# A change to a kernel

A Trainium2 kernel in raw Bass. Each change is traced through the code before it is run; then its result is given, and at the end why.

## The inputs

From the reference program:

~~~python
kernel_name = 'mk_lm_tower_d1_tok_ids512_r4_6e5a39'
~~~

The reference program's inputs, by name, type and shape:

~~~text
x: int32 [2, 1024]
mask_BS_i1_0: int32 [2, 1024]
itok_BS_0_999: int32 [2, 1024]
itok_BS_0_63: int32 [2, 1024]
mask_BS_i0_1: int32 [2, 1024]
mask_BS_b0_1: bool [2, 1024]
L0_tok_emb: float32 [128, 192]
L0_tok_Wq: float32 [2, 192, 192]
L0_tok_bq: float32 [2, 192]
L0_tok_Wk: float32 [2, 192, 192]
L0_tok_bk: float32 [2, 192]
L0_tok_Wv: float32 [2, 192, 192]
L0_tok_bv: float32 [2, 192]
L0_tok_Wo: float32 [2, 192, 192]
L0_tok_bo: float32 [2, 192]
L0_tok_W1: float32 [2, 768, 192]
L0_tok_b1: float32 [2, 768]
L0_tok_W2: float32 [2, 192, 768]
L0_tok_b2: float32 [2, 192]
L0_tok_g1: float32 [2, 192]
L0_tok_beta1: float32 [2, 192]
L0_tok_g2: float32 [2, 192]
L0_tok_beta2: float32 [2, 192]
L0_tok_gf: float32 [192]
L0_tok_betaf: float32 [192]
L0_tok_Wc: float32 [128, 192]
L0_tok_bc: float32 [128]
L0_attn_decay_logit: float32 [128]
L0_attn_W_out: float32 [128, 128]
L0_attn_b_out: float32 [128]
L0_attn_conv_w: float32 [128, 1, 5]
L0_attn_conv_b: float32 [128]
L0_attn_ln1_g: float32 [128]
L0_attn_ln1_b: float32 [128]
L0_attn_ln2_g: float32 [128]
L0_attn_ln2_b: float32 [128]
L0_attn_W1: float32 [256, 128]
L0_attn_b1: float32 [256]
L0_attn_W2: float32 [128, 256]
L0_attn_b2: float32 [128]
L0_ffn_Wg: float32 [128, 8]
L0_ffn_bg: float32 [8]
L0_ffn_W1: float32 [8, 128, 512]
L0_ffn_b1: float32 [8, 512]
L0_ffn_W2: float32 [8, 512, 128]
L0_ffn_b2: float32 [8, 128]
~~~

## The kernel

This version passes the check below. Parts that the changes do not touch are left out, as marked.

~~~python
from contextlib import ExitStack
import numpy as np
import concourse.bass as bass
from concourse import mybir
ALU = mybir.AluOpType
ACT = mybir.ActivationFunctionType
AX = mybir.AxisListType
F32 = mybir.dt.float32
BF16 = mybir.dt.bfloat16
F16 = mybir.dt.float16
I32 = mybir.dt.int32
U8 = mybir.dt.uint8
P = 128
B, T = 2, 1024
NB = T // P
CH = 512
NC = T // CH
BPC = CH // P
L, D, H, FF = 2, 192, 12, 768
DH = D // H
DLO, DHI = D // 2, D // 2
DM = 128
HID = 256
KC = 5
E, EH = 8, 512
EPS = 1e-5
BAND_OUT = -1e9
KB_HI, KB_LO = -9984.0, -16.0
Q_ROWS = ((0, 16, 32), (48, 64), (80,))
K_ROWS = ((0, 48, 80), (16, 64), (32,))
NPIECE = 96
R_BIAS = 96
R_FULL = 98
R_MAX = 100
K_NAT = 100
K_ALL = 103
VW = 3 * DH + 1
HH = H // 2
LEAD = 24
PV_LAG = 4
NT = (B * T + E * (P - 1)) // P
REGION = B * T + P
ROWS = E * REGION
RW = 2 * DM + 2
NO_TOKEN = float(1 << 30)
XBUF, WBUF, OBUF = 4, 3, 4
WB = EH + EH // P + DM
RT_BASE = 0
RT_STARTS = RT_BASE + E
RT_TILE = RT_STARTS + B * NB
RT_E = RT_TILE + NT
RT_TOKEN = RT_E + E
RT_PREFER = RT_TOKEN + NB
RT_WIDTH = RT_PREFER + E
SHARE = 6
RING = 6
U = NB * H
ROW = U - LEAD
def window(n):
    return [m for m in (n - 1, n, n + 1) if 0 <= m < NB]
def program(nc, x, xcol, pad, emb, wqkv, wo, w1, w2, lnr, lnl, lnf, wc, ident, band, cols, decay, convw, wout, bo2,
            ln12, aw1, ab1, aw2, ab2, wg, bg, mwb, mw2, mb2, route, earlier, qrows, krows, out):
    with ExitStack() as ctx:
        def sb(name, shape, dt):
            return ctx.enter_context(nc.sbuf_tensor(name, shape, dt))
        work_sems = []
        def sem(name, work=True):
            s = ctx.enter_context(nc.semaphore(name))
            if work:
                work_sems.append(s)
            return s
        ps = [ctx.enter_context(nc.psum_tensor(f"bank{i}", [P, CH], F32)) for i in range(8)]
        psb = [p[:, :].bitcast(BF16) for p in ps]
        vst = sb("vst", [P, NB, H, VW], BF16)
# ... lines 75 to 95 left out
        idf = sb("idf", [P, P], F32)
        idb = sb("idb", [P, P], BF16)
# ... lines 98 to 102 left out
        onesb = sb("onesb", [P, P], BF16)
# ... lines 104 to 108 left out
        k0s = sb("k0s", [P, H], BF16)
        q0s = sb("q0s", [P, H, H], BF16)
        v0b = sb("v0b", [P, H, DH], F32)
        v0t = sb("v0t", [P, 2, H, DH], F32)
        nmx = sb("nmx", [P, 3, H], F32)
        nm = sb("nm", [P, H], F32)
        nmr = sb("nmr", [P, H], F32)
        mcat = sb("mcat", [P, 3, H], BF16)
        mtr = sb("mtr", [3 * H, 2, P], BF16)
        dg0 = sb("dg0", [P, 4, H], F32)
        eg = sb("eg", [P, 4, H], F32)
        pvt = sb("pvt", [P, 2, 4, HH, DH], F32)
        den = sb("den", [P, 2, 2, HH], F32)
        att = sb("att", [P, 2, D], F32)
# ... lines 123 to 154 left out
        before = sb("before", [P, P], BF16)
# ... lines 156 to 164 left out
        with ExitStack() as layers:
            def lsb(name, shape, dt):
                return layers.enter_context(nc.sbuf_tensor(name, shape, dt))
            stack = lsb("stack", [P, 2 * H, T], BF16)
            with ExitStack() as pieces:
                nat = pieces.enter_context(nc.sbuf_tensor("nat", [P, NB, 2 * H, NPIECE], BF16))
            p32 = lsb("p32", [P, RING, 3 * P], F32)
            p1 = lsb("p1", [P, RING, 3 * P], F16)
            p2 = lsb("p2", [P, RING, 3 * P], F16)
# ... lines 174 to 184 left out
        with ExitStack() as retention:
            def rsb(name, width):
                return retention.enter_context(nc.sbuf_tensor(name, [P, width], F32))[:, :]
# ... lines 188 to 199 left out
        xs = nc.dram_tensor("xs", [ROWS, RW], F32, kind="Internal").ap()
# ... lines 201 to 231 left out
        dve_own = sem("dve_own")
# ... lines 233 to 250 left out
        v0_ready = sem("v0_ready")
        nat_mm = sem("nat_mm")
        max_done = sem("max_done")
        sg_mm = sem("sg_mm")
        m_ready = sem("m_ready")
        mt_mm = sem("mt_mm")
        mt_copied = sem("mt_copied")
        m_in = [sem(f"m_in{i}") for i in range(2)]
        dg_ready = sem("dg_ready")
        eg_ready = sem("eg_ready")
# ... lines 261 to 266 left out
        pvg_ready = sem("pvg_ready")
        comb = sem("comb")
        at_mm = sem("at_mm")
        at_copied = sem("at_copied")
# ... lines 271 to 309 left out
        ROUNDS = 1 + L + 1
        class Link:
            def __init__(self, eng, own):
                self.eng, self.own, self.count = eng, own, 0
            def link(self, ins):
                self.count += 1
                ins.then_inc(self.own, 1)
                self.eng.wait_ge(self.own, self.count)
            def mark(self, ins):
                self.count += 1
                ins.then_inc(self.own, 1)
                return self.count
            def restart(self):
                self.count = 0
        class Stages:
            def __init__(self, eng):
                self.eng, self.count = eng, 0
            def meet(self):
                self.arrive()
                self.pass_()
            def arrive(self):
                self.count += 1
                self.eng.drain().then_inc(stage, 1)
            def pass_(self):
                self.eng.wait_ge(stage, 4 * self.count)
            def restart(self):
                self.count = 0
        def end_round(eng, r, clears=False):
            eng.drain().then_inc(arrive, 1)
            eng.wait_ge(arrive, 5 * r + 5)
            eng.sem_inc(spare, 1)
            if clears:
                eng.sem_clear(range(first, last + 1))
            eng.drain().then_inc(go, 1)
            eng.wait_ge(go, 5 * r + 5)
            eng.sem_inc(spare, 1)
        def blk(n, k=1):
            return slice(n * P, (n + k) * P)
        def nat_bank(v):
            return ps[v % 4] if v < LEAD else ps[v % 2]
        def half(b):
            return slice(b * HH, (b + 1) * HH)
# ... lines 352 to 358 left out
        ]
# ... lines 360 to 362 left out
        def _(sp):
            def load_qkv(l):
                w = wqkv[bass.ds(l, 1), :, :].rearrange("o k n -> (o k) n")
                sp.dma_start(wqa[:, :], w[0:DLO, :]).then_inc(wqkv_in, 16)
                sp.dma_start(wqb[0:DHI + 1, :], w[DLO:D + 1, :]).then_inc(wqkv_in, 16)
            def load_rest(l):
                o = wo[bass.ds(l, 1), :, :].rearrange("o k n -> (o k) n")
                a = w1[bass.ds(l, 1), :, :].rearrange("o k n -> (o k) n")
                b = w2[bass.ds(l, 1), :, :].rearrange("o k n -> (o k) n")
                r = lnr[bass.ds(l, 1), :, :].to_broadcast([P, 5, D])
                g = lnl[bass.ds(l, 1), :, :].rearrange("o k n -> (o k) n")
                for dst, src in ((woa[:, :], o[0:DLO, :]), (wob[0:DHI + 1, :], o[DLO:D + 1, :]),
                                 (w1a[:, :], a[0:DLO, :]), (w1b[0:DHI + 1, :], a[DLO:D + 1, :]),
                                 (w2s[:, :, :], b.rearrange("(j p) n -> p j n", p=P)),
                                 (lnrow[:, :, :], r),
                                 (lna[:, :], g[0:DLO, :]), (lnb[0:DHI, :], g[DLO:D, :])):
                    sp.dma_start(dst, src).then_inc(wrest_in, 16)
# ... lines 380 to 384 left out
            with sp.Fori(0, B) as b:
# ... lines 386 to 393 left out
                with sp.Fori(0, L) as l:
                    sp.dma_start(stack[R_BIAS:R_MAX, 0:H, :].rearrange("p h t -> p (h t)"), qrows).then_inc(rows_in, 16)
                    sp.dma_start(stack[R_MAX:K_ALL, H:2 * H, :].rearrange("p h t -> p (h t)"), krows).then_inc(rows_in, 16)
                    for h in range(H):
                        sp.dma_start(stack[R_BIAS:R_MAX, H + h, :], kbrow[0:1, :, :]).then_inc(kb_out, 16)
                    load_rest(l)
                    for n in range(NB):
                        sp.wait_ge(mt_copied, n + 1)
                        for i in range(3):
                            sp.dma_start(stack[R_MAX + i:R_MAX + i + 1, 0:H, blk(n)],
                                         mtr[i * H:(i + 1) * H, n % 2, :]).then_inc(m_in[n % 2], 16)
                    sp.wait_ge(m_in[0], 48 * NB // 2)
                    sp.wait_ge(m_in[1], 48 * NB // 2)
                    load_qkv(1 - l)
                    sp.wait_ge(wqkv_in, 32)
# ... lines 409 to 429 left out
        def _(pool):
# ... lines 431 to 445 left out
            def rstd_of(j):
                pool.wait_ge(y_stats, j + 1)
                nc.gpsimd.tensor_tensor(rstd[:, j % 4:j % 4 + 1], ve[:, j % 4:j % 4 + 1], colc[:, 3:4],
                                        ALU.pow).then_inc(y_rstd, 1)
            def rstd_of_half(j, w, c):
                cb = slice(c * BPC, (c + 1) * BPC)
                pool.wait_ge(c_stats, j + 1)
                ch.link(nc.gpsimd.tensor_tensor(cve[:, w, cb], cmv[:, w, cb, 1], epst[:, :].to_broadcast([P, BPC]), ALU.add))
                nc.gpsimd.tensor_tensor(crs[:, w, cb], cve[:, w, cb], colc[:, 3:4].to_broadcast([P, BPC]),
                                        ALU.pow).then_inc(c_rstd, 1)
            def residual(j):
                k, n = divmod(j, NB)
                pool.wait_ge(z_ready, j + 1)
                ch.link(nc.gpsimd.tensor_tensor(resid[:, n, :], zt[:, j % 4, :], lnrow[:, 2 * k, :], ALU.mult))
                nc.gpsimd.tensor_tensor(resid[:, n, :], resid[:, n, :], lnrow[:, 2 * k + 1, :],
                                        ALU.add).then_inc(resid_ready, 1)
            with pool.Fori(0, B) as b:
# ... lines 463 to 468 left out
                with pool.Fori(0, L) as l:
# ... lines 470 to 472 left out
                    for s in range(U + 18):
                        u = s - 1
                        if 0 <= u < U and u % SHARE != SHARE - 1:
                            pool.wait_ge(p1_ready, u + 1)
                            if u >= RING:
                                pool.wait_ge(pv_mm, u - RING + 1)
                            w = len(window(u // H)) * P
                            nc.gpsimd.tensor_tensor(p2[:, u % RING, 0:w], p32[:, u % RING, 0:w], p1[:, u % RING, 0:w],
                                                    ALU.subtract).then_inc(p2_pool, 1)
                        n, r = divmod(s, H)
                        for g, at in ((0, 4), (1, 10)):
                            if r == at and n < NB:
                                k = 2 * n + g
                                if g == 0:
                                    pool.wait_ge(eg_ready, n + 1)
                                if k == 0:
                                    pool.wait_ge(v0_ready, 1)
                                if k >= 2:
                                    pool.wait_ge(comb, k - 1)
                                nc.gpsimd.tensor_tensor(
                                    pvt[:, g, 0, :, :], v0b[:, half(g), :],
                                    eg[:, n % 4, half(g)].unsqueeze(2).to_broadcast([P, HH, DH]),
                                    ALU.mult).then_inc(pvg_ready, 1)
                    sg.meet()
                    pool.wait_ge(wrest_in, 128)
                    ch.link(nc.gpsimd.tensor_tensor(lnrow[:, 1, :], lnrow[:, 1, :], lnrow[:, 4, :], ALU.add))
                    for kind, j in SEQ_C:
# ... lines 500 to 535 left out
        def _(act):
            sg = Stages(act)
            for dst, src in consts[early:]:
                act.dma_start(dst, src).then_inc(const_in, 16)
            act.wait_ge(const_in, 16 * len(consts))
            nc.scalar.activation(idb[:, :], idf[:, :], ACT.Copy)
            nc.scalar.activation(bandb[:, :, :], bandf[:, :, :], ACT.Copy)
            act.drain().then_inc(setup, 1)
            act.wait_ge(setup, 5)
            def norm_out(j, k, dst, gb):
                act.wait_ge(z_mm, j + 1)
                bank = ps[4 + j % 2]
                for i, (d, (g, o)) in enumerate(zip(dst, gb)):
                    ins = nc.scalar.activation(d, bank[0:d.shape[0], i * P:(i + 1) * P], ACT.Identity, bias=o, scale=g)
                ins.then_inc(ln_out, 1)
            def norm_out_d(n):
                act.wait_ge(z_mm, NB + n + 1)
                nc.scalar.activation(xn[:, 2 + n * P:2 + (n + 1) * P], ps[4 + n % 2][:, 0:P], ACT.Identity,
                                     bias=l12[:, 1:2], scale=l12[:, 0:1]).then_inc(ln_out, 1)
            with act.Fori(0, B) as b:
# ... lines 556 to 560 left out
                with act.Fori(0, L) as l:
# ... lines 562 to 585 left out
                    for s in range(-LEAD, U + 18):
# ... lines 587 to 592 left out
                        if s == ROW + 19:
                            act.wait_ge(ft_mm, 1)
                            nc.scalar.activation(f1[:, :, :], ps[0][:, 0:NB * H].rearrange("p (n h) -> p n h", h=H),
                                                 ACT.Copy).then_inc(f1_ready, 1)
                        if s == U + 7:
                            act.wait_ge(oc_mm, 1)
                            nc.scalar.activation(ata[:, 0:1], ps[2][0:DLO, 0:1], ACT.Copy)
                            nc.scalar.activation(atb[0:DHI, 0:1], ps[2][0:DHI, 8:9], ACT.Copy).then_inc(oc_copied, 1)
                        for n in range(NB):
                            if s == H * n - 5:
                                act.wait_ge(mt_mm, n + 1)
                                if n >= 2:
                                    act.wait_ge(m_in[n % 2], 48 * (n // 2))
                                nc.scalar.activation(mtr[:, n % 2, :], psb[5][0:3 * H, 64:64 + P],
                                                     ACT.Copy).then_inc(mt_copied, 1)
                                act.wait_ge(dg_ready, n + 1)
                                nc.scalar.activation(eg[:, n % 4, :], dg0[:, n % 4, :], ACT.Exp).then_inc(eg_ready, 1)
                        if 0 <= s < U:
                            w = len(window(s // H)) * P
                            act.wait_ge(t_mm, s + 1)
                            if s >= RING:
                                act.wait_ge(pv_mm, s - RING + 1)
                            nc.scalar.activation(p32[:, s % RING, 0:w], ps[2 + s % 3][:, 0:w], ACT.Exp).then_inc(p32_ready, 1)
                            nc.scalar.activation(p1[:, s % RING, 0:w], ps[2 + s % 3][:, 0:w], ACT.Exp).then_inc(p1_ready, 1)
                        for n in range(NB):
                            if s == H * (n + 1) + 9 + 1:
                                act.wait_ge(at_mm, n + 1)
                                t0 = n == 0
                                nc.scalar.activation(ata[:, n * P + t0:(n + 1) * P], ps[5][0:DLO, P + t0:2 * P], ACT.Copy)
                                nc.scalar.activation(atb[0:DHI, n * P + t0:(n + 1) * P],
                                                     ps[5][0:DHI, 2 * P + t0:3 * P], ACT.Copy).then_inc(at_copied, 1)
                    sg.meet()
                    act.wait_ge(wrest_in, 128)
# ... lines 626 to 685 left out
        def _(dve):
# ... lines 687 to 694 left out
            def stats(j, src):
                ch.link(nc.vector.bn_stats(stt_[:, j % 4, :], src))
                ch.link(nc.vector.bn_aggr(mv[:, j % 4, :], stt_[:, j % 4, :]))
                nc.vector.tensor_scalar(ve[:, j % 4:j % 4 + 1], mv[:, j % 4, 1:2], EPS, None, ALU.add).then_inc(y_stats, 1)
            def normed(j, src, dst):
                dve.wait_ge(y_rstd, j + 1)
                return nc.vector.tensor_scalar(dst, src, mv[:, j % 4, 0:1], rstd[:, j % 4:j % 4 + 1],
                                               ALU.subtract, ALU.mult)
            def heads(t):
                return t.rearrange("p (h d) -> p h d", d=DH)
            with dve.Fori(0, B) as b:
# ... lines 706 to 716 left out
                with dve.Fori(0, L) as l:
# ... lines 718 to 752 left out
                    for s in range(-LEAD, U + 18):
                        v, u = s + LEAD, s - 1
                        if s == -LEAD + 2:
                            dve.wait_ge(v0_mm, 1)
                            for g in range(2):
                                pv = ps[6 + g][:, 0:HH * VW].rearrange("p (h w) -> p h w", w=VW)
                                ch.link(nc.vector.tensor_copy(v0t[:, 0, half(g), :], pv[:, :, 2 * DH:3 * DH]))
                                ch.link(nc.vector.tensor_tensor(v0t[:, 1, half(g), :], pv[:, :, DH:2 * DH],
                                                                v0t[:, 0, half(g), :], ALU.add))
                                ins = nc.vector.tensor_tensor(v0b[:, half(g), :], pv[:, :, 0:DH], v0t[:, 1, half(g), :],
                                                              ALU.add)
                            ins.then_inc(v0_ready, 1)
                        if s == ROW + 12:
                            dve.wait_ge(f_mm, 1)
# ... lines 767 to 788 left out
                        n, r = divmod(s + 10, H)
                        maximum = 0 <= n < NB and r <= 2
                        if maximum and r == 0:
                            dve.wait_ge(max_done, H * n + H)
                            dve.wait_ge(sg_mm, n + 1)
                            m_link = ch.mark(nc.vector.scalar_tensor_tensor(nm[:, :], ps[5][:, 0:H], -1.0, nmx[:, n % 3, :],
                                                                            ALU.mult, ALU.min))
                        if maximum and r == 1:
                            dve.wait_ge(dve_own, m_link)
                            m_link = ch.mark(nc.vector.tensor_tensor(nmr[:, :], nm[:, :], mcat[:, 0, :], ALU.subtract))
                        if maximum and r == 2:
                            dve.wait_ge(dve_own, m_link)
                            nc.vector.tensor_tensor(mcat[:, 2, :], nmr[:, :], mcat[:, 1, :], ALU.subtract)
                        cn, cr = divmod(s - 10, H)
                        g, cr = divmod(cr, 6)
                        combine = 0 <= cn < NB and cr <= 2
                        pv = ps[6 + g][:, 0:HH * VW].rearrange("p (h w) -> p h w", w=VW)
                        t = pvt[:, g, :, :, :]
                        if combine and cr == 0:
                            dve.wait_ge(pv_mm, H * cn + HH * (g + 1))
                            dve.wait_ge(pvg_ready, 2 * cn + g + 1)
                            nc.vector.tensor_tensor(den[:, g, 0, :], pv[:, :, 3 * DH], eg[:, cn % 4, half(g)], ALU.add)
                            c_link = ch.mark(nc.vector.tensor_tensor(t[:, 1, :, :], pv[:, :, 2 * DH:3 * DH], t[:, 0, :, :],
                                                                     ALU.add))
                        if combine and cr == 1:
                            dve.wait_ge(dve_own, c_link)
                            nc.vector.reciprocal(den[:, g, 1, :], den[:, g, 0, :])
                            c_link = ch.mark(nc.vector.tensor_tensor(t[:, 2, :, :], pv[:, :, DH:2 * DH], t[:, 1, :, :],
                                                                     ALU.add))
                        if combine and cr == 2:
                            dve.wait_ge(dve_own, c_link)
                            c_link = ch.mark(nc.vector.tensor_tensor(t[:, 3, :, :], pv[:, :, 0:DH], t[:, 2, :, :], ALU.add))
# ... lines 821 to 826 left out
                        if 0 <= u < U and u % SHARE == SHARE - 1:
# ... lines 828 to 831 left out
                            nc.vector.tensor_tensor(p2[:, u % RING, 0:w], p32[:, u % RING, 0:w], p1[:, u % RING, 0:w],
                                                    ALU.subtract).then_inc(p2_dve, 1)
                        if maximum and r == 0:
                            if n >= 1:
                                dve.wait_ge(mt_mm, n)
                            dve.wait_ge(dve_own, m_link)
                            m_link = ch.mark(nc.vector.tensor_copy(mcat[:, 0, :], nm[:, :]))
                        if maximum and r == 1:
                            dve.wait_ge(dve_own, m_link)
                            m_link = ch.mark(nc.vector.tensor_copy(mcat[:, 1, :], nmr[:, :]))
                        if maximum and r == 2:
                            nc.vector.tensor_tensor(dg0[:, n % 4, :], ps[5][:, 0:H], nm[:, :], ALU.add).then_inc(dg_ready, 1)
                        if combine and cr == 2:
                            dve.wait_ge(dve_own, c_link)
                            if cn >= 2 and g == 0:
                                dve.wait_ge(at_mm, cn - 1)
                            nc.vector.tensor_tensor(
                                heads(att[:, cn % 2, :])[:, half(g), :], t[:, 3, :, :],
                                den[:, g, 1, :].unsqueeze(2).to_broadcast([P, HH, DH]), ALU.mult).then_inc(comb, 1)
# ... lines 851 to 880 left out
                def half_stats(w, c, src):
                    for n in range(c * BPC, (c + 1) * BPC):
                        ins = nc.vector.bn_stats(cst[:, n, :], src[:, blk(n)])
                    ch.link(ins)
                    for n in range(c * BPC, (c + 1) * BPC):
                        ins = nc.vector.bn_aggr(cmv[:, w, n, :], cst[:, n, :])
                    ins.then_inc(c_stats, 1)
                def c_normed(w, n, src, dst):
                    return nc.vector.tensor_scalar(dst, src[:, blk(n)], cmv[:, w, n, 0:1], crs[:, w, n:n + 1],
                                                   ALU.subtract, ALU.mult)
# ... lines 891 to 938 left out
                def each(t):
                    return t.unsqueeze(1).to_broadcast([P, BPC, E])
# ... lines 941 to 977 left out
                def each_tile(t):
                    return t.unsqueeze(2).to_broadcast([P, NT, E])
                def each_e(t):
                    return t.unsqueeze(1).to_broadcast([P, NT, E])
# ... lines 982 to 1023 left out
        def _(pe):
# ... lines 1025 to 1029 left out
            def ln_transpose(j, zc, width):
                pe.wait_ge(z_ready, zc + 1)
                if zc >= 2:
                    pe.wait_ge(ln_out, zc - 1)
                bank = ps[4 + zc % 2]
                if width == D:
                    nc.tensor.transpose(bank[0:DLO, 0:P], zt[:, zc % 4, 0:DLO], idf[:, :])
                    ins = nc.tensor.transpose(bank[0:DHI, P:2 * P], zt[:, zc % 4, DLO:D], idf[:, :])
                else:
                    ins = nc.tensor.transpose(bank[:, 0:P], zt[:, zc % 4, 0:P], idf[:, :])
                ins.then_inc(z_mm, 1)
            with pe.Fori(0, B) as b:
# ... lines 1042 to 1047 left out
                with pe.Fori(0, L) as l:
# ... lines 1049 to 1068 left out
                    for g in range(2):
                        ins = mm(ps[6 + g][:, 0:HH * VW], onesb[0:1, :], vst[0:1, 0, half(g), :], start=True, stop=True)
# ... lines 1071 to 1074 left out
                    for s in range(-LEAD, U + 18):
# ... lines 1076 to 1125 left out
                        for n in range(NB):
                            if s == H * n - 11:
                                if n >= 3:
                                    pe.wait_ge(at_copied, n - 2)
                                elif n >= 1:
                                    pe.wait_ge(mt_copied, n)
                                for g in range(H):
                                    ins = mm(ps[5][:, g:g + 1], stack[0:K_NAT, g, blk(n)], k0s[0:K_NAT, g:g + 1],
                                             start=True, stop=True)
                                ins.then_inc(sg_mm, 1)
                            if s == H * n - 6:
                                pe.wait_ge(dg_ready, n + 1)
                                nc.tensor.transpose(psb[5][0:3 * H, 64:64 + P],
                                                    mcat[:, :, :].rearrange("p i h -> p (i h)"), idb[:, :]).then_inc(mt_mm, 1)
                            if s == H * (n + 1) + 9:
                                if n + 2 < NB:
                                    pe.wait_ge(mt_copied, n + 3)
                                elif n >= 1:
                                    pe.wait_ge(at_copied, n)
                                pe.wait_ge(comb, 2 * n + 2)
                                nc.tensor.transpose(ps[5][0:DLO, P:2 * P], att[:, n % 2, 0:DLO], idf[:, :])
                                nc.tensor.transpose(ps[5][0:DHI, 2 * P:3 * P], att[:, n % 2, DLO:D],
                                                    idf[:, :]).then_inc(at_mm, 1)
                        if 0 <= s < U:
                            n, h = divmod(s, H)
                            if h == 0:
                                pe.wait_ge(m_in[n % 2], 48 * (n // 2 + 1))
                            if s == 0:
                                pe.wait_ge(max_done, LEAD)
# ... lines 1155 to 1165 left out
                        if 0 <= w < U:
# ... lines 1167 to 1176 left out
                            win = window(n)
                            out_ps = ps[6 + g][:, i * VW:(i + 1) * VW]
                            for a, m in enumerate(win):
                                for pt in (p1, p2):
                                    ins = mm(out_ps, pt[:, w % RING, blk(a)], vst[:, m, h, :],
                                             start=a == 0 and pt is p1, stop=a == len(win) - 1 and pt is p2)
# ... lines 1183 to 1226 left out
                def convolve(n):
                    for k in range(KC):
                        mm(ps[n % 4][:, 0:DM], xn[:, n * P + k:(n + 1) * P + k], diag[:, k, :], start=k == 0, stop=False)
# ... lines 1230 to 1271 left out
                def groups(c, a, z):
                    return ps[6 + c][:, (a - c * BPC) * E:(z - c * BPC) * E]
                def again(m, k):
                    return selb[:, m:m + 1, :].to_broadcast([P, k, E])
# ... lines 1276 to 1311 left out
    def y(i):
        seq.append(("y", i))
        if i >= 1:
            seq.append(("z", i - 1))
# ... lines 1316 to 1333 left out
SEQ_C = _seq_c()
_OUTS = [((2, 1024, 128), 'float32')]
def kernel(**inputs):
# ... lines 1337 to 1344 left out
    def cat(ws, bs):
        w = _np.concatenate([_np.transpose(g[t + n], (0, 2, 1)) for n in ws], axis=2)
        r = _np.concatenate([g[t + n][:, None, :] for n in bs], axis=2)
        return _np.concatenate([w, r], axis=1)
    def row(v):
        return v.reshape(1, -1)
    def columns(*vs):
        return _np.stack(vs, axis=-1)
# ... lines 1353 to 1355 left out
    cols = _np.zeros((P, 4), _np.float32)
# ... lines 1357 to 1367 left out
    arrays = {
# ... lines 1369 to 1377 left out
        "wout": g[a + "W_out"].T, "bo2": _np.stack([g[a + "b_out"], g[a + "conv_b"]]),
# ... lines 1379 to 1390 left out
    for name, v in arrays.items():
        v = _np.ascontiguousarray(v)
        held[f"in_{name}"] = v
        args.append(nc.dram_tensor(f"in_{name}", v.shape, _mybir.dt.from_np(v.dtype), kind="ExternalInput").ap())
    for i, (shape, dtype) in enumerate(_OUTS):
        args.append(nc.dram_tensor(f"out_{i}", shape, _mybir.dt.from_np(_np.dtype(dtype)), kind="ExternalOutput").ap())
# ... lines 1397 to 1400 left out
~~~

## The check

Each version is built for the chip and then run in the instruction-level simulator with its race detector on. The run must end, and the outputs must be finite and agree with the reference within bounds. A version can fail by a data race, a semaphore race, a deadlock, NaN or inf, wrong values, a read of memory that it has not written, or a refusal by the build. The simulator fills memory that was never written with NaN and refuses most reads of bytes that still belong to an earlier tile.

## Change 1, to the kernel above

~~~diff
--- before.py
+++ after.py
@@ -54,11 +54,13 @@
 RT_WIDTH = RT_PREFER + E
 SHARE = 6
 RING = 6
+GW = HH * VW
+T0 = 320
 U = NB * H
 ROW = U - LEAD
 def window(n):
     return [m for m in (n - 1, n, n + 1) if 0 <= m < NB]
-def program(nc, x, xcol, pad, emb, wqkv, wo, w1, w2, lnr, lnl, lnf, wc, ident, band, cols, decay, convw, wout, bo2,
+def program(nc, x, xcol, pad, emb, wqkv, wo, w1, w2, lnr, lnl, lnf, wc, ident, band, cols, decay, convw, wout, bo2, owner,
             ln12, aw1, ab1, aw2, ab2, wg, bg, mwb, mw2, mb2, route, earlier, qrows, krows, out):
     with ExitStack() as ctx:
         def sb(name, shape, dt):
@@ -71,6 +73,8 @@
             return s
         ps = [ctx.enter_context(nc.psum_tensor(f"bank{i}", [P, CH], F32)) for i in range(8)]
         psb = [p[:, :].bitcast(BF16) for p in ps]
+        m_ps, r_ps = ps[5][0:H, P:2 * P], ps[5][0:H, 2 * P:3 * P]
+        eg_ps = ps[5][:, :].bitcast(F16)[0:2 * H, 6 * P:7 * P]
         vst = sb("vst", [P, NB, H, VW], BF16)
         xa = sb("xa", [DLO, T], F32)
         xb = sb("xb", [P, T], F32)
@@ -108,17 +112,17 @@
         resv = sb("resv", [P, 2, D], F32)
         k0s = sb("k0s", [P, H], BF16)
         q0s = sb("q0s", [P, H, H], BF16)
-        v0b = sb("v0b", [P, H, DH], F32)
-        v0t = sb("v0t", [P, 2, H, DH], F32)
+        v0d = sb("v0d", [2 * H, 2, GW], BF16)
+        own = sb("own", [2 * H, 2, GW], BF16)
+        idh = sb("idh", [P, P], F16)
         nmx = sb("nmx", [P, 3, H], F32)
         nm = sb("nm", [P, H], F32)
-        nmr = sb("nmr", [P, H], F32)
-        mcat = sb("mcat", [P, 3, H], BF16)
-        mtr = sb("mtr", [3 * H, 2, P], BF16)
+        mtr = sb("mtr", [H, 2, 3, P], BF16)
         dg0 = sb("dg0", [P, 4, H], F32)
         eg = sb("eg", [P, 4, H], F32)
-        pvt = sb("pvt", [P, 2, 4, HH, DH], F32)
-        den = sb("den", [P, 2, 2, HH], F32)
+        egh = sb("egh", [P, 4, 2, H], F16)
+        egt = sb("egt", [2 * H, 2, P], F16)
+        den = sb("den", [P, 2, HH], F32)
         att = sb("att", [P, 2, D], F32)
         fst = sb("fst", [H, 4], F32)
         f1 = sb("f1", [P, NB, H], F16)
@@ -252,9 +256,14 @@
         nat_mm = sem("nat_mm")
         max_done = sem("max_done")
         sg_mm = sem("sg_mm")
-        m_ready = sem("m_ready")
         mt_mm = sem("mt_mm")
-        mt_copied = sem("mt_copied")
+        m_hi = sem("m_hi")
+        m_rest = sem("m_rest")
+        m_mid = sem("m_mid")
+        m_lo = sem("m_lo")
+        eg_rest = sem("eg_rest")
+        et_mm = sem("et_mm")
+        et_copied = sem("et_copied")
         m_in = [sem(f"m_in{i}") for i in range(2)]
         dg_ready = sem("dg_ready")
         eg_ready = sem("eg_ready")
@@ -264,7 +273,6 @@
         p2_pool = sem("p2_pool")
         p2_dve = sem("p2_dve")
         pv_mm = sem("pv_mm")
-        pvg_ready = sem("pvg_ready")
         comb = sem("comb")
         at_mm = sem("at_mm")
         at_copied = sem("at_copied")
@@ -356,6 +364,7 @@
             (dcol[:, 0:1], decay), (cw[:, :], convw), (wos[:, :], wout), (bo2s[:, :], bo2),
             (l12[:, :], ln12), (aw1s[:, :], aw1), (ab1s[:, :], ab1), (aw2s[:, :, :], aw2), (ab2s[:, :], ab2),
             (wgs[:, :], wg), (bgs[:, :], bg.to_broadcast([P, E])), (rts[:, :], route), (before[:, :], earlier),
+            (own[:, :, :], owner),
         ]
         early = 10
         block = ctx.enter_context(nc.Block())
@@ -398,10 +407,10 @@
                         sp.dma_start(stack[R_BIAS:R_MAX, H + h, :], kbrow[0:1, :, :]).then_inc(kb_out, 16)
                     load_rest(l)
                     for n in range(NB):
-                        sp.wait_ge(mt_copied, n + 1)
-                        for i in range(3):
+                        for i, piece in enumerate((m_hi, m_mid, m_lo)):
+                            sp.wait_ge(piece, n + 1)
                             sp.dma_start(stack[R_MAX + i:R_MAX + i + 1, 0:H, blk(n)],
-                                         mtr[i * H:(i + 1) * H, n % 2, :]).then_inc(m_in[n % 2], 16)
+                                         mtr[:, n % 2, i, :]).then_inc(m_in[n % 2], 16)
                     sp.wait_ge(m_in[0], 48 * NB // 2)
                     sp.wait_ge(m_in[1], 48 * NB // 2)
                     load_qkv(1 - l)
@@ -470,8 +479,13 @@
                     ch.restart()
                     sg.restart()
                     sg.meet()
-                    for s in range(U + 18):
+                    for s in range(-LEAD, U + 18):
                         u = s - 1
+                        n, o = divmod(s + H, H)
+                        if 0 <= n < NB and o == 5:
+                            pool.wait_ge(eg_ready, n + 1)
+                            nc.gpsimd.tensor_tensor(egh[:, n % 4, 1, :], eg[:, n % 4, :], egh[:, n % 4, 0, :],
+                                                    ALU.subtract).then_inc(eg_rest, 1)
                         if 0 <= u < U and u % SHARE != SHARE - 1:
                             pool.wait_ge(p1_ready, u + 1)
                             if u >= RING:
@@ -479,20 +493,6 @@
                             w = len(window(u // H)) * P
                             nc.gpsimd.tensor_tensor(p2[:, u % RING, 0:w], p32[:, u % RING, 0:w], p1[:, u % RING, 0:w],
                                                     ALU.subtract).then_inc(p2_pool, 1)
-                        n, r = divmod(s, H)
-                        for g, at in ((0, 4), (1, 10)):
-                            if r == at and n < NB:
-                                k = 2 * n + g
-                                if g == 0:
-                                    pool.wait_ge(eg_ready, n + 1)
-                                if k == 0:
-                                    pool.wait_ge(v0_ready, 1)
-                                if k >= 2:
-                                    pool.wait_ge(comb, k - 1)
-                                nc.gpsimd.tensor_tensor(
-                                    pvt[:, g, 0, :, :], v0b[:, half(g), :],
-                                    eg[:, n % 4, half(g)].unsqueeze(2).to_broadcast([P, HH, DH]),
-                                    ALU.mult).then_inc(pvg_ready, 1)
                     sg.meet()
                     pool.wait_ge(wrest_in, 128)
                     ch.link(nc.gpsimd.tensor_tensor(lnrow[:, 1, :], lnrow[:, 1, :], lnrow[:, 4, :], ALU.add))
@@ -539,6 +539,7 @@
                 act.dma_start(dst, src).then_inc(const_in, 16)
             act.wait_ge(const_in, 16 * len(consts))
             nc.scalar.activation(idb[:, :], idf[:, :], ACT.Copy)
+            nc.scalar.activation(idh[:, :], idf[:, :], ACT.Copy)
             nc.scalar.activation(bandb[:, :, :], bandf[:, :, :], ACT.Copy)
             act.drain().then_inc(setup, 1)
             act.wait_ge(setup, 5)
@@ -598,15 +599,21 @@
                             act.wait_ge(oc_mm, 1)
                             nc.scalar.activation(ata[:, 0:1], ps[2][0:DLO, 0:1], ACT.Copy)
                             nc.scalar.activation(atb[0:DHI, 0:1], ps[2][0:DHI, 8:9], ACT.Copy).then_inc(oc_copied, 1)
-                        for n in range(NB):
-                            if s == H * n - 5:
-                                act.wait_ge(mt_mm, n + 1)
-                                if n >= 2:
-                                    act.wait_ge(m_in[n % 2], 48 * (n // 2))
-                                nc.scalar.activation(mtr[:, n % 2, :], psb[5][0:3 * H, 64:64 + P],
-                                                     ACT.Copy).then_inc(mt_copied, 1)
-                                act.wait_ge(dg_ready, n + 1)
-                                nc.scalar.activation(eg[:, n % 4, :], dg0[:, n % 4, :], ACT.Exp).then_inc(eg_ready, 1)
+                        n, o = divmod(s + H, H)
+                        if 0 <= n < NB and o == 2:
+                            act.wait_ge(dg_ready, n + 1)
+                            nc.scalar.activation(eg[:, n % 4, :], dg0[:, n % 4, :], ACT.Exp)
+                            nc.scalar.activation(egh[:, n % 4, 0, :], dg0[:, n % 4, :], ACT.Exp).then_inc(eg_ready, 1)
+                            act.wait_ge(mt_mm, n + 1)
+                            if n >= 2:
+                                act.wait_ge(m_in[n % 2], 48 * (n // 2))
+                            nc.scalar.activation(mtr[:, n % 2, 0, :], m_ps, ACT.Copy).then_inc(m_hi, 1)
+                        if 0 <= n < NB and o == 4:
+                            act.wait_ge(m_rest, n + 1)
+                            nc.scalar.activation(mtr[:, n % 2, 1, :], r_ps, ACT.Copy).then_inc(m_mid, 1)
+                        if 0 <= n < NB and o == 9:
+                            act.wait_ge(et_mm, n + 1)
+                            nc.scalar.activation(egt[:, n % 2, :], eg_ps, ACT.Copy).then_inc(et_copied, 1)
                         if 0 <= s < U:
                             w = len(window(s // H)) * P
                             act.wait_ge(t_mm, s + 1)
@@ -615,7 +622,7 @@
                             nc.scalar.activation(p32[:, s % RING, 0:w], ps[2 + s % 3][:, 0:w], ACT.Exp).then_inc(p32_ready, 1)
                             nc.scalar.activation(p1[:, s % RING, 0:w], ps[2 + s % 3][:, 0:w], ACT.Exp).then_inc(p1_ready, 1)
                         for n in range(NB):
-                            if s == H * (n + 1) + 9 + 1:
+                            if s == H * n + 21:
                                 act.wait_ge(at_mm, n + 1)
                                 t0 = n == 0
                                 nc.scalar.activation(ata[:, n * P + t0:(n + 1) * P], ps[5][0:DLO, P + t0:2 * P], ACT.Copy)
@@ -755,12 +762,7 @@
                         if s == -LEAD + 2:
                             dve.wait_ge(v0_mm, 1)
                             for g in range(2):
-                                pv = ps[6 + g][:, 0:HH * VW].rearrange("p (h w) -> p h w", w=VW)
-                                ch.link(nc.vector.tensor_copy(v0t[:, 0, half(g), :], pv[:, :, 2 * DH:3 * DH]))
-                                ch.link(nc.vector.tensor_tensor(v0t[:, 1, half(g), :], pv[:, :, DH:2 * DH],
-                                                                v0t[:, 0, half(g), :], ALU.add))
-                                ins = nc.vector.tensor_tensor(v0b[:, half(g), :], pv[:, :, 0:DH], v0t[:, 1, half(g), :],
-                                                              ALU.add)
+                                ins = nc.vector.tensor_tensor(v0d[:, g, :], ps[6 + g][0:2 * H, 0:GW], own[:, g, :], ALU.mult)
                             ins.then_inc(v0_ready, 1)
                         if s == ROW + 12:
                             dve.wait_ge(f_mm, 1)
@@ -786,38 +788,17 @@
                                         heads(og[:, i, :])[:, half(g), :], v_[:, :, i * DH:(i + 1) * DH],
                                         heads(bm[0:H, :])[:, half(g), :], ALU.mult)
                             ins.then_inc(og_ready, 1)
-                        n, r = divmod(s + 10, H)
-                        maximum = 0 <= n < NB and r <= 2
-                        if maximum and r == 0:
-                            dve.wait_ge(max_done, H * n + H)
-                            dve.wait_ge(sg_mm, n + 1)
-                            m_link = ch.mark(nc.vector.scalar_tensor_tensor(nm[:, :], ps[5][:, 0:H], -1.0, nmx[:, n % 3, :],
-                                                                            ALU.mult, ALU.min))
-                        if maximum and r == 1:
-                            dve.wait_ge(dve_own, m_link)
-                            m_link = ch.mark(nc.vector.tensor_tensor(nmr[:, :], nm[:, :], mcat[:, 0, :], ALU.subtract))
-                        if maximum and r == 2:
-                            dve.wait_ge(dve_own, m_link)
-                            nc.vector.tensor_tensor(mcat[:, 2, :], nmr[:, :], mcat[:, 1, :], ALU.subtract)
+                        n, o = divmod(s + H, H)
                         cn, cr = divmod(s - 10, H)
-                        g, cr = divmod(cr, 6)
-                        combine = 0 <= cn < NB and cr <= 2
-                        pv = ps[6 + g][:, 0:HH * VW].rearrange("p (h w) -> p h w", w=VW)
-                        t = pvt[:, g, :, :, :]
-                        if combine and cr == 0:
+                        g, cr = divmod(cr, HH)
+                        combine = 0 <= cn < NB and cr == 0
+                        pv = ps[6 + g][:, 0:GW].rearrange("p (h w) -> p h w", w=VW)
+                        pieces_sum = ps[6 + g][:, T0:T0 + HH * DH].rearrange("p (h d) -> p h d", d=DH)
+                        if combine:
                             dve.wait_ge(pv_mm, H * cn + HH * (g + 1))
-                            dve.wait_ge(pvg_ready, 2 * cn + g + 1)
-                            nc.vector.tensor_tensor(den[:, g, 0, :], pv[:, :, 3 * DH], eg[:, cn % 4, half(g)], ALU.add)
-                            c_link = ch.mark(nc.vector.tensor_tensor(t[:, 1, :, :], pv[:, :, 2 * DH:3 * DH], t[:, 0, :, :],
-                                                                     ALU.add))
-                        if combine and cr == 1:
-                            dve.wait_ge(dve_own, c_link)
-                            nc.vector.reciprocal(den[:, g, 1, :], den[:, g, 0, :])
-                            c_link = ch.mark(nc.vector.tensor_tensor(t[:, 2, :, :], pv[:, :, DH:2 * DH], t[:, 1, :, :],
-                                                                     ALU.add))
-                        if combine and cr == 2:
-                            dve.wait_ge(dve_own, c_link)
-                            c_link = ch.mark(nc.vector.tensor_tensor(t[:, 3, :, :], pv[:, :, 0:DH], t[:, 2, :, :], ALU.add))
+                            nc.vector.tensor_reduce(pieces_sum, pv[:, :, 0:3 * DH].rearrange("p h (i d) -> p h d i", d=DH),
+                                                    AX.X, ALU.add)
+                            c_link = ch.mark(nc.vector.reciprocal(den[:, g, :], pv[:, :, 3 * DH]))
                         if v < U:
                             vn, h = divmod(v, H)
                             w = len(window(vn)) * P
@@ -831,23 +812,28 @@
                             w = len(window(u // H)) * P
                             nc.vector.tensor_tensor(p2[:, u % RING, 0:w], p32[:, u % RING, 0:w], p1[:, u % RING, 0:w],
                                                     ALU.subtract).then_inc(p2_dve, 1)
-                        if maximum and r == 0:
+                        if 0 <= n < NB and o == 0:
                             if n >= 1:
                                 dve.wait_ge(mt_mm, n)
-                            dve.wait_ge(dve_own, m_link)
-                            m_link = ch.mark(nc.vector.tensor_copy(mcat[:, 0, :], nm[:, :]))
-                        if maximum and r == 1:
-                            dve.wait_ge(dve_own, m_link)
-                            m_link = ch.mark(nc.vector.tensor_copy(mcat[:, 1, :], nmr[:, :]))
-                        if maximum and r == 2:
+                            dve.wait_ge(max_done, H * n + H)
+                            dve.wait_ge(sg_mm, n + 1)
+                            ch.link(nc.vector.scalar_tensor_tensor(nm[:, :], ps[5][:, 0:H], -1.0, nmx[:, n % 3, :],
+                                                                   ALU.mult, ALU.min))
                             nc.vector.tensor_tensor(dg0[:, n % 4, :], ps[5][:, 0:H], nm[:, :], ALU.add).then_inc(dg_ready, 1)
-                        if combine and cr == 2:
+                        if 0 <= n < NB and o == 4:
+                            dve.wait_ge(m_hi, n + 1)
+                            nc.vector.tensor_tensor(r_ps, m_ps, mtr[:, n % 2, 0, :], ALU.subtract).then_inc(m_rest, 1)
+                        if 0 <= n < NB and o == 6:
+                            dve.wait_ge(m_mid, n + 1)
+                            nc.vector.tensor_tensor(mtr[:, n % 2, 2, :], r_ps, mtr[:, n % 2, 1, :],
+                                                    ALU.subtract).then_inc(m_lo, 1)
+                        if combine:
                             dve.wait_ge(dve_own, c_link)
                             if cn >= 2 and g == 0:
                                 dve.wait_ge(at_mm, cn - 1)
                             nc.vector.tensor_tensor(
-                                heads(att[:, cn % 2, :])[:, half(g), :], t[:, 3, :, :],
-                                den[:, g, 1, :].unsqueeze(2).to_broadcast([P, HH, DH]), ALU.mult).then_inc(comb, 1)
+                                heads(att[:, cn % 2, :])[:, half(g), :], pieces_sum,
+                                den[:, g, :].unsqueeze(2).to_broadcast([P, HH, DH]), ALU.mult).then_inc(comb, 1)
                     sg.meet()
                     for kind, i in SEQ_C:
                         y = ps[i % 4][:, 0:D]
@@ -1067,7 +1053,7 @@
                         ins.then_inc(tr_mm, 1)
                     sg.meet()
                     for g in range(2):
-                        ins = mm(ps[6 + g][:, 0:HH * VW], onesb[0:1, :], vst[0:1, 0, half(g), :], start=True, stop=True)
+                        ins = mm(ps[6 + g][0:2 * H, 0:GW], onesb[0:1, 0:2 * H], vst[0:1, 0, half(g), :], start=True, stop=True)
                     ins.then_inc(v0_mm, 1)
                     pe.wait_ge(kb_out, 16 * H)
                     pe.wait_ge(rows_in, 32)
@@ -1123,29 +1109,33 @@
                                 ins = mm(s_ps[:, blk(i)], idb[:, :], bandb[:, 0 if m < n else 1, :], start=False,
                                          stop=(i, m) == edges[-1])
                             ins.then_inc(nat_mm, 1)
-                        for n in range(NB):
-                            if s == H * n - 11:
-                                if n >= 3:
-                                    pe.wait_ge(at_copied, n - 2)
-                                elif n >= 1:
-                                    pe.wait_ge(mt_copied, n)
-                                for g in range(H):
-                                    ins = mm(ps[5][:, g:g + 1], stack[0:K_NAT, g, blk(n)], k0s[0:K_NAT, g:g + 1],
-                                             start=True, stop=True)
-                                ins.then_inc(sg_mm, 1)
-                            if s == H * n - 6:
-                                pe.wait_ge(dg_ready, n + 1)
-                                nc.tensor.transpose(psb[5][0:3 * H, 64:64 + P],
-                                                    mcat[:, :, :].rearrange("p i h -> p (i h)"), idb[:, :]).then_inc(mt_mm, 1)
-                            if s == H * (n + 1) + 9:
-                                if n + 2 < NB:
-                                    pe.wait_ge(mt_copied, n + 3)
-                                elif n >= 1:
-                                    pe.wait_ge(at_copied, n)
-                                pe.wait_ge(comb, 2 * n + 2)
-                                nc.tensor.transpose(ps[5][0:DLO, P:2 * P], att[:, n % 2, 0:DLO], idf[:, :])
-                                nc.tensor.transpose(ps[5][0:DHI, 2 * P:3 * P], att[:, n % 2, DLO:D],
-                                                    idf[:, :]).then_inc(at_mm, 1)
+                        n, o = divmod(s + H + 1, H)
+                        if 0 <= n < NB and o == 0:
+                            if n >= 1:
+                                pe.wait_ge(et_copied, n)
+                            if n >= 3:
+                                pe.wait_ge(at_copied, n - 2)
+                            for g in range(H):
+                                ins = mm(ps[5][:, g:g + 1], stack[0:K_NAT, g, blk(n)], k0s[0:K_NAT, g:g + 1],
+                                         start=True, stop=True)
+                            ins.then_inc(sg_mm, 1)
+                        if 0 <= n < NB and o == 3:
+                            pe.wait_ge(dg_ready, n + 1)
+                            nc.tensor.transpose(m_ps, nm[:, :], idf[:, :]).then_inc(mt_mm, 1)
+                        if 0 <= n < NB and o == 9:
+                            pe.wait_ge(m_lo, n + 1)
+                            pe.wait_ge(eg_rest, n + 1)
+                            nc.tensor.transpose(eg_ps, egh[:, n % 4, :, :].rearrange("p i h -> p (i h)"),
+                                                idh[:, :]).then_inc(et_mm, 1)
+                        n, o = divmod(s - 20, H)
+                        if 0 <= n < NB and o == 0:
+                            if n >= NB - 2:
+                                pe.wait_ge(at_copied, n)
+                                pe.wait_ge(et_copied, NB)
+                            pe.wait_ge(comb, 2 * n + 2)
+                            nc.tensor.transpose(ps[5][0:DLO, P:2 * P], att[:, n % 2, 0:DLO], idf[:, :])
+                            nc.tensor.transpose(ps[5][0:DHI, 2 * P:3 * P], att[:, n % 2, DLO:D],
+                                                idf[:, :]).then_inc(at_mm, 1)
                         if 0 <= s < U:
                             n, h = divmod(s, H)
                             if h == 0:
@@ -1174,12 +1164,16 @@
                                 pe.wait_ge(p2_dve, w // SHARE + 1)
                             else:
                                 pe.wait_ge(p2_pool, w + 1 - w // SHARE)
+                            if i == 0:
+                                pe.wait_ge(et_copied, n + 1)
+                                mm(ps[6 + g][:, 0:GW], egt[:, n % 2, :], v0d[:, g, :], start=True, stop=False)
                             win = window(n)
                             out_ps = ps[6 + g][:, i * VW:(i + 1) * VW]
                             for a, m in enumerate(win):
                                 for pt in (p1, p2):
                                     ins = mm(out_ps, pt[:, w % RING, blk(a)], vst[:, m, h, :],
-                                             start=a == 0 and pt is p1, stop=a == len(win) - 1 and pt is p2)
+                                             start=False,
+                                             stop=i == HH - 1 and a == len(win) - 1 and pt is p2)
                             ins.then_inc(pv_mm, 1)
                     sg.meet()
                     pe.wait_ge(wrest_in, 128)
@@ -1365,6 +1359,10 @@
     route[:, RT_E:RT_E + E] = _np.arange(E)
     route[:, RT_TOKEN:RT_TOKEN + NB] = P * _np.arange(NB)[None, :] + _np.arange(P)[:, None]
     route[:, RT_PREFER:RT_PREFER + E] = E - _np.arange(E)
+    owner = _np.zeros((2 * H, 2, HH, VW), _mybir.dt.np(_mybir.dt.bfloat16))
+    for h in range(H):
+        owner[h::H, h // HH, h % HH, :] = 1.0
+    owner = owner.reshape(2 * H, 2, GW)
     arrays = {
         "x": g["x"], "xcol": g["x"].reshape(B, NB, P).transpose(0, 2, 1), "pad": g["mask_BS_b0_1"].view(_np.int32), "emb": g[t + "emb"],
         "wqkv": cat(["Wq", "Wk", "Wv"], ["bq", "bk", "bv"]), "wo": cat(["Wo"], ["bo"]), "w1": cat(["W1"], ["b1"]),
@@ -1375,7 +1373,7 @@
         "wc": _np.concatenate([g[t + "Wc"].T, row(g[t + "bc"])]),
         "ident": _np.eye(P, dtype=_np.float32), "band": _np.stack([low, high], axis=1), "cols": cols,
         "decay": g[a + "decay_logit"].reshape(-1, 1), "convw": g[a + "conv_w"].reshape(DM, KC),
-        "wout": g[a + "W_out"].T, "bo2": _np.stack([g[a + "b_out"], g[a + "conv_b"]]),
+        "wout": g[a + "W_out"].T, "bo2": _np.stack([g[a + "b_out"], g[a + "conv_b"]]), "owner": owner,
         "ln12": columns(*(g[a + n] for n in ("ln1_g", "ln1_b", "ln2_g", "ln2_b"))),
         "aw1": g[a + "W1"].T, "ab1": g[a + "b1"].reshape(2, P).T,
         "aw2": g[a + "W2"].T.reshape(2, P, DM).transpose(1, 0, 2), "ab2": row(g[a + "b2"]),
~~~

### Trace

1. Inventory, in diff order.
- Constants: `GW = HH * VW` = 6*49 = 294 and `T0 = 320`. New input `owner`.
- Views in bank 5: `m_ps` fp32 columns 128:256, `r_ps` 256:384, `eg_ps` fp16 columns 768:896, which are fp32 384:448.
- Buffers: `v0d`, `own`, `idh`, `egh`, `egt` are new, `mtr` is reshaped, and `v0b`, `v0t`, `nmr`, `mcat`, `pvt` are gone. `den` shrinks.
- Semaphores: `m_hi`, `m_rest`, `m_mid`, `m_lo`, `eg_rest`, `et_mm`, `et_copied` are added. `m_ready`, `mt_copied`, `pvg_ready` are gone.
- SP: three row DMAs per block, each behind its own piece.
- Pool: `egh` low half; the `pvt` product is removed.
- ACT: `idh`, two exponentials, `mtr` pieces 0 and 1, the `egt` copy.
- DVE: `v0d`, a reduce in place of the three piece adds, the `den` add gone, the maximum split through PSUM.
- PE: smaller v0 matmul, new transposes in bank 5, a rank-24 matmul opening each group in banks 6 and 7.
- Host: the `owner` array.

2. New names. `own` is added to the constant list, and ACT waits for `16 * len(consts)` before `setup`. `idh` is written before `setup`. `owner[h::H, ...]` sets rows h and h+12, matching the 24 rows of `egt` (high halves 0..11, low halves 12..23). The host shape [24, 2, 294] matches the tile.

3. Operand rules. `r_ps` is written by DVE as fp32, a legal 4-byte PSUM write, with one PSUM input (`m_ps`) and one SBUF input. `eg_ps` is an fp16 transpose output of 128 dense elements starting on a word boundary, as the Trainium skill's PSUM page asks for pairs. The last column is 448, inside the bank. `T0 + HH * DH` = 320+96 = 416, also inside 512. The reduce has one PSUM input and an fp32 PSUM output.

4. Does `start=False` on every head accumulate properly? The matmul at `i == 0` covers columns 0:294 on all partitions with `start=True`, setting their bits, and six heads then add to them. The 49th column of `v0d` is the ones column times the owner mask, so the denominator receives eg without the removed `den` add. `pieces_sum` at 320:416 lies outside the matmul outputs, and VectorE writes do not touch the bits. The arithmetic holds.

5. Split of the maximum, block n. PE at s=12n-13 writes columns 0:12 (`sg_mm`). DVE at 12n-12 computes `nm` and `dg0`. PE at 12n-10 waits `dg_ready` and transposes `nm`. ACT at 12n-10 waits `mt_mm`, copies `m_ps`, increments `m_hi`. DVE at 12n-8 waits `m_hi` and writes `r_ps`; ACT at 12n-8 waits `m_rest`; DVE at 12n-6 waits `m_mid`, increments `m_lo`. Each bank-5 access here waits for the previous engine. `nm` is single-buffered, and `dve.wait_ge(mt_mm, n)` protects its rewrite.

6. `mtr` slot n%2: ACT waits `m_in[n % 2]` at 48*(n//2) before piece 0. For n=2 that is 48, all three DMAs of block 0. DVE's piece 2 comes after `m_mid`, hence after that wait. The three DMAs of block n+2 cannot be issued before `m_hi` reaches n+3, so PE's threshold 48*(n//2+1) counts only complete blocks.

7. Deadlock trace. For n=0: PE -13, DVE -12, PE -10, ACT -10, DVE -8, ACT -8, DVE -6, Pool -7 (`eg_ready`), PE -4 (`m_lo`, `eg_rest`), ACT -3, then PV at w=0 on s=4 with `et_copied` 1. For n=7 the same ends at ACT s=81, before PE s=88. PE's sg at 12n-13 waits `et_copied` n, given by ACT at 12n-15, and `at_copied` n-2, given also at 12n-15. Every visible wait points backwards or to a same-step instruction without a return edge, so no cycle appears.

8. `v0_ready` lost its Pool waiter. Who orders `v0d` before PE reads it at w=0? DVE writes it at s=-22 and its queue is strict FIFO; the later `ch.link` and `dg_ready` at s=-12 follow it, and PE waits `dg_ready`. Whether a hidden PV line also waits for `v0_ready` is left out. The comb guard on the reuse of banks 6 and 7 lies in left-out lines too, so nothing is concluded there. `c_link` on the reciprocal covers the earlier reduce by the same FIFO order.

9. Bank 5 between blocks. The attention transposes of block n are issued when `s - 20` = 12n, that is s=12n+20. The `eg_ps` transpose of block m is issued at s=12m-4; with m=n+2 that is also 12n+20, and it stands first in the code. So for n=0, at s=20, PE issues:
- `nc.tensor.transpose(eg_ps, ...)` for block 2, making `et_mm` 3;
- then, with `n >= NB - 2` false, only `pe.wait_ge(comb, 2)`;
- then transposes into `ps[5][0:DLO, P:2 * P]` and `ps[5][0:DHI, 2 * P:3 * P]`.

ACT at s=21 has `act.wait_ge(et_mm, 3)` and reads `eg_ps`, bank 5, partitions 0:24.

10. Is that read ordered before the attention transposes? `comb` = 2 comes from DVE at s=16, which waits for `pv_mm` 12 and nothing on `egt` of block 2. A PE wait on `et_copied` 3 is at w=24, s=28, and the next sg (n=3, s=23) also waits `et_copied` 3; both are after the transposes. `m_lo` and `eg_rest` come before the read. Nothing in the other direction exists either: ACT's copy waits `et_mm` only. So PE may write quadrant 0 (and 1, 2) of bank 5 while ACT reads quadrant 0.

11. The columns differ: 128:384 against 384:448. That does not help, since the Trainium skill's PSUM page says disjoint columns of one bank and quadrant still collide when two engines access them together. The removed line `pe.wait_ge(mt_copied, n + 3)` closed this kind of pair; its old columns were also disjoint. The new code waits for `et_copied` only for n=6 and 7, with value `NB`, where no younger `eg_ps` transpose follows.

12. Repetition: n=0..5 all have the pair (s=20, 32, ..., 80). At n=5 it is block 7's `eg_ps` read against block 5's transposes. The WAR on the `m_ps`/`r_ps` columns is closed, since `m_lo` n+3 was waited first, and sg of n+3 waits `at_copied` n+1.

13. Remaining: `egt` slot n%2 is rewritten at ACT s=12n-3 after `et_mm` n+1, and PE's reads for block n-2 were at s=12n-20 and 12n-14, earlier in PE order. `egh` has four slots and is safe likewise.

14. Weighing: values, shapes and waits otherwise look sound. The finding is one unordered pair on bank 5, PE attention transposes against the ACT `egt` copy, first met at n=0. A checker that follows bank conflicts should report it as a race; only a column-level check would miss it.

Verdict before the run: it fails with a data race (chance of passing: 12 in 100).

### Result

The version passed the check. It also gave the right result on a Trainium2 chip.

## Why change 1 passed

A near version read memory that it had not written, or went out of bounds:

~~~text
RuntimeError: Attempt to read data for sbuf tensor eg (id: 50) accessed memory that's uninitialized
~~~

From that version to this one:

~~~diff
--- before.py
+++ after.py
@@ -483,5 +483,5 @@
                         u = s - 1
                         n, o = divmod(s + H, H)
-                        if n < NB and o == 5:
+                        if 0 <= n < NB and o == 5:
                             pool.wait_ge(eg_ready, n + 1)
                             nc.gpsimd.tensor_tensor(egh[:, n % 4, 1, :], eg[:, n % 4, :], egh[:, n % 4, 0, :],
@@ -1173,5 +1173,6 @@
                                 for pt in (p1, p2):
                                     ins = mm(out_ps, pt[:, w % RING, blk(a)], vst[:, m, h, :],
-                                             start=False, stop=a == len(win) - 1 and pt is p2)
+                                             start=False,
+                                             stop=i == HH - 1 and a == len(win) - 1 and pt is p2)
                             ins.then_inc(pv_mm, 1)
                     sg.meet()
~~~

The tightest new access is ACT's copy of `eg_ps` for block n+2, beside PE's attention transposes of block n in bank 5. For n=0 PE issues both at s=20: first the `eg_ps` transpose (`et_mm` 3), then the two attention transposes, then, under `if 0 <= s < U:`, the scores of unit 20. ACT reads `eg_ps` at s=21, after its own s=20 exponential, which waits `act.wait_ge(t_mm, s + 1)`, that is 21. The increment of `t_mm` is in left-out lines, most likely in that score block. Per the Trainium skill, TensorE matmuls complete in order and the ScalarE queue is FIFO, so the read then follows the transposes. On the other side, PE's next write into bank 5, columns 0:12 (`sg_mm`) at s=23, has `pe.wait_ge(et_copied, n)` with n=3.

The near version lacked `0 <=` on Pool. The loop now begins at s=-24, so s=-19 gives n=-1, o=5. `pool.wait_ge(eg_ready, 0)` is met at once, and `eg[:, n % 4, :]` is slot 3, not yet written: the message names `eg`. The extra `eg_rest` increment would also let PE's wait through one block early (not run). The other difference, in `stop`, does not touch `eg`; the skill records no hardware effect of `last_mm`.

The trace in hindsight. Step 10 went wrong. It searched PE's waits for one that holds back the transposes, then said "Nothing in the other direction exists either: ACT's copy waits `et_mm` only." That looked at the wait beside the copy and not at what ACT had already passed on its queue. The printed `act.wait_ge(t_mm, s + 1)` in the s=20 exponential, with PE's printed order (attention transposes above `if 0 <= s < U:`), points to the missing order, although the `t_mm` increment itself is not printed. The same holds for all six pairs of step 12: for n=5, ACT's s=80 exponential waits `t_mm` 81 before the read at s=81. Steps 11 and 14 applied the bank rule, which is sound, to a pair that is likely ordered.

Step 8's FIFO argument holds because of the waits it rests on (`dg_ready`, `c_link`): the Trainium skill says queue order alone does not make a same-engine read-after-write safe. For `pieces_sum` it is the waited mark on the later `reciprocal` that answers that warning.

To carry over. When a change drops a direct wait between two engines on one PSUM bank, check both directions, including the waits each engine has already passed earlier on its queue. When a loop's start moves below zero, check every `divmod` guard for a lower bound.
